# Bucket counting with two scratch rows and unrolled trips, and row centering split into parts with the squares moved to ScalarE

A Trainium2 kernel in raw Bass, reviewed for correctness before it was run.

## The reference

~~~python
import numpy as np
import jax
import jax.numpy as jnp
def _softmax(x, axis=-1):
    return jax.nn.softmax(x, axis=axis)
def _gelu(x):
    return jax.nn.gelu(x, approximate=True)
def _silu(x):
    return jax.nn.silu(x)
def _sigmoid(x):
    return jax.nn.sigmoid(x)
def _layernorm(x, axis=-1, eps=1e-05):
    m = jnp.mean(x, axis=axis, keepdims=True)
    v = jnp.var(x, axis=axis, keepdims=True)
    return (x - m) / jnp.sqrt(v + eps)
def _scatter_add(tgt, idx, src, axis=0):
    return tgt.at[idx].add(src)
def _segment_sum(src, seg, n):
    return jax.ops.segment_sum(src, seg, n)
kernel_name = 'mk_gnn_preln_d4_gnn_r8_97339c'
def setup_inputs(seed: int=0):
    np.random.seed(seed)
    _w = jnp.asarray
    def _rec_inputs():
        import jax
        import jax.numpy as jnp
        _gk = jax.random.key(seed)
        x = -0.000202 + 1 * jax.random.normal(jax.random.fold_in(_gk, 1), (6250, 128), jnp.float32)
        _s = jax.random.randint(jax.random.fold_in(_gk, 2), (50000,), 0, 6250, jnp.int32)
        _d = jax.random.randint(jax.random.fold_in(_gk, 3), (50000,), 0, 6250, jnp.int32)
        _loop = jnp.arange(6250, dtype=jnp.int32)
        src = jnp.concatenate([_s, _d, _loop])
        dst = jnp.concatenate([_d, _s, _loop])
        _o = jnp.argsort(dst, stable=True)
        src = src[_o]
        dst = dst[_o]
        edge_attr_4 = 0.000735704 + 1.0001 * jax.random.normal(jax.random.fold_in(_gk, 11), (106250, 4), jnp.float32)
        return (x, src, dst, edge_attr_4)
    x, src, dst, edge_attr_4 = _rec_inputs()
    def _L0_gnn_setup():
        import jax, jax.numpy as jnp
        import numpy as np
        N_NODES = 6250
        N_EDGES = 62500
        D_FEAT = 128
        key = jax.random.key(seed)
        k1, k2 = jax.random.split(key)
        x = jax.random.normal(k1, (N_NODES, D_FEAT), dtype=jnp.float32)
        edge_index = jax.random.randint(k2, (2, N_EDGES), 0, N_NODES, dtype=jnp.int64)
        return {'x': x, 'edge_index': edge_index}
    _L0_gnn_all = _L0_gnn_setup()
    _L0_gnn_in = {k: v for k, v in _L0_gnn_all.items() if k in ()}
    del _L0_gnn_all
    def _L1_gnn_setup():
        import jax, jax.numpy as jnp
        import numpy as np
        N = 5000
        E = 80000
        IN_DIM = 128
        HID_DIM = 128
        OUT_DIM = 128
        HEADS = 8
        DH1 = HID_DIM // HEADS
        DH2 = OUT_DIM // HEADS
        NEG_SLOPE = 0.2
        LN_EPS = 1e-05
        def gatv2_layer(x, Wl, Wr, att, bias, src, dst, heads, dh):
            n = x.shape[0]
            xl = (x @ Wl).reshape(n, heads, dh)
            xr = (x @ Wr).reshape(n, heads, dh)
            m = xl[src] + xr[dst]
            e = jnp.einsum('ehd,hd->eh', jax.nn.leaky_relu(m, NEG_SLOPE), att)
            emax = jax.ops.segment_max(e, dst, num_segments=n)
            ex = jnp.exp(e - emax[dst])
            denom = jax.ops.segment_sum(ex, dst, num_segments=n)
            alpha = ex / denom[dst]
            out = jax.ops.segment_sum(alpha[..., None] * xl[src], dst, num_segments=n)
            return out.reshape(n, heads * dh) + bias
        def layer_norm(x, g, b):
            mu = jnp.mean(x, axis=-1, keepdims=True)
            var = jnp.mean((x - mu) ** 2, axis=-1, keepdims=True)
            return (x - mu) * jax.lax.rsqrt(var + LN_EPS) * g + b
        key = jax.random.key(seed)
        ks = jax.random.split(key, 12)
        s1 = 1.0 / np.sqrt(IN_DIM)
        s2 = 1.0 / np.sqrt(HID_DIM)
        return {'x': jax.random.normal(ks[0], (N, IN_DIM), jnp.float32), 'edge_idx': jax.random.randint(ks[1], (2, E), 0, N), 'Wl1': jax.random.normal(ks[2], (IN_DIM, HEADS * DH1), jnp.float32) * s1, 'Wr1': jax.random.normal(ks[3], (IN_DIM, HEADS * DH1), jnp.float32) * s1, 'att1': jax.random.normal(ks[4], (HEADS, DH1), jnp.float32) * s2, 'b1': jnp.zeros((HEADS * DH1,), jnp.float32), 'g1': jnp.ones((HID_DIM,), jnp.float32), 'be1': jnp.zeros((HID_DIM,), jnp.float32), 'Wl2': jax.random.normal(ks[5], (HID_DIM, HEADS * DH2), jnp.float32) * s2, 'Wr2': jax.random.normal(ks[6], (HID_DIM, HEADS * DH2), jnp.float32) * s2, 'att2': jax.random.normal(ks[7], (HEADS, DH2), jnp.float32) * s2, 'b2': jnp.zeros((HEADS * DH2,), jnp.float32), 'g2': jnp.ones((OUT_DIM,), jnp.float32), 'be2': jnp.zeros((OUT_DIM,), jnp.float32)}
    _L1_gnn_all = _L1_gnn_setup()
    _L1_gnn_in = {k: v for k, v in _L1_gnn_all.items() if k in ('Wl1', 'Wr1', 'att1', 'b1', 'g1', 'be1', 'Wl2', 'Wr2', 'att2', 'b2', 'g2', 'be2')}
    del _L1_gnn_all
    def _L2_gnn_setup():
        import jax, jax.numpy as jnp
        import numpy as np
        N, E, DIN, DOUT = (6250, 78125, 128, 128)
        def gcn_conv(x, W, b, src, dst, n):
            loops = jnp.arange(n, dtype=src.dtype)
            src2 = jnp.concatenate([src, loops])
            dst2 = jnp.concatenate([dst, loops])
            ones = jnp.ones(src2.shape[0], dtype=x.dtype)
            deg = jax.ops.segment_sum(ones, dst2, num_segments=n)
            dinv = jnp.where(deg > 0, jax.lax.rsqrt(deg), 0.0)
            norm = dinv[src2] * dinv[dst2]
            h = x @ W
            msgs = h[src2] * norm[:, None]
            out = jax.ops.segment_sum(msgs, dst2, num_segments=n)
            return out + b
        key = jax.random.key(seed)
        k = jax.random.split(key, 4)
        x = jax.random.normal(k[0], (N, DIN), dtype=jnp.float32)
        edge_index = jax.random.randint(k[1], (2, E), 0, N, dtype=jnp.int32)
        s = 1.0 / np.sqrt(DIN)
        W_fwd = jax.random.uniform(k[2], (DIN, DOUT), jnp.float32, -s, s)
        W_bwd = jax.random.uniform(k[3], (DIN, DOUT), jnp.float32, -s, s)
        b_fwd = jnp.zeros((DOUT,), jnp.float32)
        b_bwd = jnp.zeros((DOUT,), jnp.float32)
        return {'x': x, 'edge_index': edge_index, 'W_fwd': W_fwd, 'b_fwd': b_fwd, 'W_bwd': W_bwd, 'b_bwd': b_bwd}
    _L2_gnn_all = _L2_gnn_setup()
    _L2_gnn_in = {k: v for k, v in _L2_gnn_all.items() if k in ('W_fwd', 'b_fwd', 'W_bwd', 'b_bwd')}
    del _L2_gnn_all
    def _L3_gnn_setup():
        import jax, jax.numpy as jnp
        import numpy as np
        N_NODES = 12500
        N_EDGES = 80000
        IN_DIM = 128
        OUT_DIM = 128
        EDGE_DIM = 4
        N_GROUPS = 8
        EPS = 1e-05
        def group_norm(h, gamma, beta):
            E, C = h.shape
            hg = h.reshape(E, N_GROUPS, C // N_GROUPS)
            mean = jnp.mean(hg, axis=-1, keepdims=True)
            var = jnp.mean(jnp.square(hg - mean), axis=-1, keepdims=True)
            hg = (hg - mean) * jax.lax.rsqrt(var + EPS)
            return hg.reshape(E, C) * gamma + beta
        key = jax.random.key(seed)
        ks = jax.random.split(key, 9)
        x = jax.random.normal(ks[0], (N_NODES, IN_DIM), dtype=jnp.float32)
        edge_index = jax.random.randint(ks[1], (2, N_EDGES), 0, N_NODES, dtype=jnp.int64)
        edge_attr = jax.random.normal(ks[2], (N_EDGES, EDGE_DIM), dtype=jnp.float32)
        d_in = 2 * IN_DIM + EDGE_DIM
        W1 = jax.random.uniform(ks[3], (d_in, OUT_DIM), jnp.float32, -1, 1) / np.sqrt(d_in)
        b1 = jax.random.uniform(ks[4], (OUT_DIM,), jnp.float32, -1, 1) / np.sqrt(d_in)
        W2 = jax.random.uniform(ks[5], (OUT_DIM, OUT_DIM), jnp.float32, -1, 1) / np.sqrt(OUT_DIM)
        b2 = jax.random.uniform(ks[6], (OUT_DIM,), jnp.float32, -1, 1) / np.sqrt(OUT_DIM)
        gn_gamma = jnp.ones((OUT_DIM,), jnp.float32)
        gn_beta = jnp.zeros((OUT_DIM,), jnp.float32)
        return {'x': x, 'edge_index': edge_index, 'edge_attr': edge_attr, 'W1': W1, 'b1': b1, 'gn_gamma': gn_gamma, 'gn_beta': gn_beta, 'W2': W2, 'b2': b2}
    _L3_gnn_all = _L3_gnn_setup()
    _L3_gnn_in = {k: v for k, v in _L3_gnn_all.items() if k in ('W1', 'b1', 'gn_gamma', 'gn_beta', 'W2', 'b2')}
    del _L3_gnn_all
    return {'x': x, 'src': src, 'dst': dst, 'edge_attr_4': edge_attr_4, 'L1_gnn_Wl1': _L1_gnn_in['Wl1'], 'L1_gnn_Wr1': _L1_gnn_in['Wr1'], 'L1_gnn_att1': _L1_gnn_in['att1'], 'L1_gnn_b1': _L1_gnn_in['b1'], 'L1_gnn_g1': _L1_gnn_in['g1'], 'L1_gnn_be1': _L1_gnn_in['be1'], 'L1_gnn_Wl2': _L1_gnn_in['Wl2'], 'L1_gnn_Wr2': _L1_gnn_in['Wr2'], 'L1_gnn_att2': _L1_gnn_in['att2'], 'L1_gnn_b2': _L1_gnn_in['b2'], 'L1_gnn_g2': _L1_gnn_in['g2'], 'L1_gnn_be2': _L1_gnn_in['be2'], 'L2_gnn_W_fwd': _L2_gnn_in['W_fwd'], 'L2_gnn_b_fwd': _L2_gnn_in['b_fwd'], 'L2_gnn_W_bwd': _L2_gnn_in['W_bwd'], 'L2_gnn_b_bwd': _L2_gnn_in['b_bwd'], 'L3_gnn_W1': _L3_gnn_in['W1'], 'L3_gnn_b1': _L3_gnn_in['b1'], 'L3_gnn_gn_gamma': _L3_gnn_in['gn_gamma'], 'L3_gnn_gn_beta': _L3_gnn_in['gn_beta'], 'L3_gnn_W2': _L3_gnn_in['W2'], 'L3_gnn_b2': _L3_gnn_in['b2']}
def reference(x, src, dst, edge_attr_4, L1_gnn_Wl1, L1_gnn_Wr1, L1_gnn_att1, L1_gnn_b1, L1_gnn_g1, L1_gnn_be1, L1_gnn_Wl2, L1_gnn_Wr2, L1_gnn_att2, L1_gnn_b2, L1_gnn_g2, L1_gnn_be2, L2_gnn_W_fwd, L2_gnn_b_fwd, L2_gnn_W_bwd, L2_gnn_b_bwd, L3_gnn_W1, L3_gnn_b1, L3_gnn_gn_gamma, L3_gnn_gn_beta, L3_gnn_W2, L3_gnn_b2):
    import jax
    import jax.numpy as jnp
    def _L0_gnn_ref(x, edge_index):
        import jax, jax.numpy as jnp
        import numpy as np
        N_NODES = 6250
        N_EDGES = 62500
        D_FEAT = 128
        row, col = (edge_index[0], edge_index[1])
        messages = jnp.take(x, row, axis=0)
        out = jax.ops.segment_sum(messages, col, num_segments=x.shape[0])
        return out
    def _L1_gnn_ref(x, edge_idx, Wl1, Wr1, att1, b1, g1, be1, Wl2, Wr2, att2, b2, g2, be2):
        import jax, jax.numpy as jnp
        import numpy as np
        N = 5000
        E = 80000
        IN_DIM = 128
        HID_DIM = 128
        OUT_DIM = 128
        HEADS = 8
        DH1 = HID_DIM // HEADS
        DH2 = OUT_DIM // HEADS
        NEG_SLOPE = 0.2
        LN_EPS = 1e-05
        def gatv2_layer(x, Wl, Wr, att, bias, src, dst, heads, dh):
            n = x.shape[0]
            xl = (x @ Wl).reshape(n, heads, dh)
            xr = (x @ Wr).reshape(n, heads, dh)
            m = xl[src] + xr[dst]
            e = jnp.einsum('ehd,hd->eh', jax.nn.leaky_relu(m, NEG_SLOPE), att)
            emax = jax.ops.segment_max(e, dst, num_segments=n)
            ex = jnp.exp(e - emax[dst])
            denom = jax.ops.segment_sum(ex, dst, num_segments=n)
            alpha = ex / denom[dst]
            out = jax.ops.segment_sum(alpha[..., None] * xl[src], dst, num_segments=n)
            return out.reshape(n, heads * dh) + bias
        def layer_norm(x, g, b):
            mu = jnp.mean(x, axis=-1, keepdims=True)
            var = jnp.mean((x - mu) ** 2, axis=-1, keepdims=True)
            return (x - mu) * jax.lax.rsqrt(var + LN_EPS) * g + b
        src, dst = (edge_idx[0], edge_idx[1])
        h = gatv2_layer(x, Wl1, Wr1, att1, b1, src, dst, HEADS, DH1)
        h = layer_norm(jax.nn.relu(h), g1, be1)
        h = gatv2_layer(h, Wl2, Wr2, att2, b2, src, dst, HEADS, DH2)
        h = layer_norm(jax.nn.relu(h), g2, be2)
        return h
    def _L2_gnn_ref(x, edge_index, W_fwd, b_fwd, W_bwd, b_bwd):
        import jax, jax.numpy as jnp
        import numpy as np
        N, E, DIN, DOUT = (6250, 78125, 128, 128)
        def gcn_conv(x, W, b, src, dst, n):
            loops = jnp.arange(n, dtype=src.dtype)
            src2 = jnp.concatenate([src, loops])
            dst2 = jnp.concatenate([dst, loops])
            ones = jnp.ones(src2.shape[0], dtype=x.dtype)
            deg = jax.ops.segment_sum(ones, dst2, num_segments=n)
            dinv = jnp.where(deg > 0, jax.lax.rsqrt(deg), 0.0)
            norm = dinv[src2] * dinv[dst2]
            h = x @ W
            msgs = h[src2] * norm[:, None]
            out = jax.ops.segment_sum(msgs, dst2, num_segments=n)
            return out + b
        src, dst = (edge_index[0], edge_index[1])
        n = x.shape[0]
        x_forward = gcn_conv(x, W_fwd, b_fwd, src, dst, n)
        x_backward = gcn_conv(x, W_bwd, b_bwd, dst, src, n)
        return jax.nn.relu(x_forward + x_backward)
    def _L3_gnn_ref(x, edge_index, edge_attr, W1, b1, gn_gamma, gn_beta, W2, b2):
        import jax, jax.numpy as jnp
        import numpy as np
        N_NODES = 12500
        N_EDGES = 80000
        IN_DIM = 128
        OUT_DIM = 128
        EDGE_DIM = 4
        N_GROUPS = 8
        EPS = 1e-05
        def group_norm(h, gamma, beta):
            E, C = h.shape
            hg = h.reshape(E, N_GROUPS, C // N_GROUPS)
            mean = jnp.mean(hg, axis=-1, keepdims=True)
            var = jnp.mean(jnp.square(hg - mean), axis=-1, keepdims=True)
            hg = (hg - mean) * jax.lax.rsqrt(var + EPS)
            return hg.reshape(E, C) * gamma + beta
        src, dst = (edge_index[0], edge_index[1])
        feat = jnp.concatenate([x[dst], x[src], edge_attr], axis=-1)
        h = feat @ W1 + b1
        h = group_norm(h, gn_gamma, gn_beta)
        h = jax.nn.silu(h)
        messages = h @ W2 + b2
        out = jax.ops.segment_sum(messages, dst, num_segments=x.shape[0])
        count = jax.ops.segment_sum(jnp.ones((messages.shape[0], 1), x.dtype), dst, num_segments=x.shape[0])
        return out / jnp.maximum(count, 1.0)
    edge_index = jnp.stack([src, dst])
    h = jnp.maximum(_layernorm(x, axis=-1), 0.0)
    x = x + _L0_gnn_ref(h, edge_index)
    h = jnp.maximum(_layernorm(x, axis=-1), 0.0)
    x = x + _L1_gnn_ref(h, edge_index, L1_gnn_Wl1, L1_gnn_Wr1, L1_gnn_att1, L1_gnn_b1, L1_gnn_g1, L1_gnn_be1, L1_gnn_Wl2, L1_gnn_Wr2, L1_gnn_att2, L1_gnn_b2, L1_gnn_g2, L1_gnn_be2)
    h = jnp.maximum(_layernorm(x, axis=-1), 0.0)
    x = x + _L2_gnn_ref(h, edge_index, L2_gnn_W_fwd, L2_gnn_b_fwd, L2_gnn_W_bwd, L2_gnn_b_bwd)
    h = jnp.maximum(_layernorm(x, axis=-1), 0.0)
    x = x + _L3_gnn_ref(h, edge_index, edge_attr_4, L3_gnn_W1, L3_gnn_b1, L3_gnn_gn_gamma, L3_gnn_gn_beta, L3_gnn_W2, L3_gnn_b2)
    return x
_drawn_inputs = setup_inputs
def setup_inputs(seed=0):
    import zlib
    import numpy as np
    out = dict(_drawn_inputs(seed))
    spreads = {'L1_gnn_b1': (0.0, 0.1),
     'L1_gnn_g1': (1.0, 0.572),
     'L1_gnn_be1': (0.0, 0.462),
     'L1_gnn_b2': (0.0, 0.4),
     'L1_gnn_g2': (1.0, 0.566),
     'L1_gnn_be2': (0.0, 0.606),
     'L2_gnn_b_fwd': (0.0, 0.8),
     'L2_gnn_b_bwd': (0.0, 0.8),
     'L3_gnn_gn_gamma': (1.0, 0.6),
     'L3_gnn_gn_beta': (0.0, 0.8)}
    factors = {'edge_attr_4': 8.0,
     'L1_gnn_Wr1': 8.0,
     'L1_gnn_att1': 5.011,
     'L1_gnn_Wr2': 8.0,
     'L1_gnn_att2': 8.0,
     'L3_gnn_b1': 8.0,
     'L3_gnn_b2': 8.0}
    for name, (base, spread) in spreads.items():
        noise = np.random.default_rng([zlib.crc32(name.encode()), seed]).standard_normal(out[name].shape)
        drawn = base * np.exp(spread * noise) if base else spread * noise
        out[name] = jnp.asarray(drawn.astype(out[name].dtype))
    for name, factor in factors.items():
        out[name] = (out[name] * factor).astype(out[name].dtype)
    return out
~~~

## The kernel before

This version passed the check below.

Parts that the change does not touch are left out, as marked.

~~~python
from contextlib import ExitStack
import concourse.bass as bass
from concourse import mybir
F32 = mybir.dt.float32
I32 = mybir.dt.int32
BF16 = mybir.dt.bfloat16
ALU = mybir.AluOpType
ACT = mybir.ActivationFunctionType
AX = mybir.AxisListType.X
P = 128
N = 6250
F = 128
E = 106250
NBLK = -(-N // P)
NPAD = NBLK * P
G = 4
GE = G * P
NG = (E + NBLK * (GE - 1)) // GE
U = 8
R = 4
NCOL = 832
LASTP = E // NCOL
LASTC = E - LASTP * NCOL
NBUK = NBLK + 1
EPAD = P * NCOL + P * 5
PADT = 8191
H = 8
D = F // H
HD = D + 1
EPS = 1e-5
SLOPE = 0.2
BIG = 1e30
STEPB = float(2 ** 96)
HC = NCOL // (NG // R)
PADR = 5
VECS = ("L1_gnn_att1 L1_gnn_b1 L1_gnn_g1 L1_gnn_be1 L1_gnn_att2 L1_gnn_b2 L1_gnn_g2 L1_gnn_be2 "
        "L2_gnn_b_fwd L2_gnn_b_bwd L3_gnn_b1 L3_gnn_gn_gamma L3_gnn_gn_beta L3_gnn_b2").split()
NVEC = len(VECS)
NWEIGHT = 9 + G + NVEC
NEWTON = 12
PARTS = 7
PBLK = NBLK // PARTS
NU = NG // U
# ... lines 44 to 64 left out
class Chain:
    def __init__(self, eng, sem):
        self.eng, self.sem, self.done, self.turns = eng, sem, 0, None
    def __call__(self, ins):
        ins.then_inc(self.sem, 1)
        self.done += 1
        self.eng.wait_ge(self.sem, self.done if self.turns is None else self.turns + self.done)
    def enter(self, i, per):
        self.turns = i * per
    def leave(self, n, per):
        self.turns = None
        self.done += (n - 1) * per
def build(nc, a, out):
    with ExitStack() as ctx:
        def sb(name, shape, dt=F32):
            return ctx.enter_context(nc.sbuf_tensor(name, shape, dt))
        def ps(name, shape, dt=F32):
            return ctx.enter_context(nc.psum_tensor(name, shape, dt))
        def sem(name):
            return ctx.enter_context(nc.semaphore(name))
        def dram(name, shape, dt=F32):
            return nc.dram_tensor(name, shape, dt, kind="Internal").ap()
# ... lines 87 to 154 left out
        half = NBLK * F // 2
        own_parts = [part.bitcast(BF16).rearrange("p (b f) -> p b f", f=F) for part in (
            xr_flat[:, 0:half], xr_flat[:, half:], h_flat[:, (U // 2 + 2) * GE:(U // 2 + 2) * GE + half])]
        own = acc[:, :, :].rearrange("p b f -> p (b f)")[:, 0:NBLK * F].rearrange("p (b f) -> p b f", f=F)
        hs = sb("hs", [P, R, F])
        hs_t = sb("hs_t", [P, R, F])
        gmax = sb("gmax", [P, 2, H])
        gseen = sb("gseen", [P, 2, G])
        gtile = sb("gtile", [P, 2, G, H])
        newmax = sb("newmax", [P, 2, H])
        max_parts = sb("max_parts", [P, 2, 3, H], BF16)
        max_rest = sb("max_rest", [P, 2, H])
        last_parts = sb("last_parts", [P, 2, 3, G * (H + 1)], BF16)
        drop = sb("drop", [P, 2, H])
        factor = sb("factor", [P, 2, H])
        shifted = sb("shifted", [P, 2, G, H])
        bank = [ps(f"bank{k}", [P, 512]) for k in range(8)]
        (consts_pool, weights_in, x_in, edges_in, edges_set, dst_copied, pads_set, pads_out, v, counts_ready,
         prefix_ready, prefix_used, group_step, group_mm, groups_ready, rank_done, hist_hot, hist_mm, scattered,
         table_set, hs_ready, turned, turned_sb, mult, mult_used, tick_mark, onehot_ready, tloc_ready, agg_ready,
         acc_ready, var_ready, sqrt_ready, final_set, stored) = [sem(n) for n in (
             "consts_pool weights_in x_in edges_in edges_set dst_copied pads_set pads_out v counts_ready "
             "prefix_ready prefix_used group_step group_mm groups_ready rank_done hist_hot hist_mm scattered "
             "table_set hs_ready turned turned_sb mult mult_used tick_mark onehot_ready tloc_ready agg_ready "
             "acc_ready var_ready sqrt_ready final_set stored").split()]
        (keys_ready, turned_hot, turned_hot_sb, spread, sum_used, score_step, score_turned, score_sb,
         seg_step, seg_turned, max_ready, max_step, max_spread, shift_step, factor_ready, weight_ready,
         weighted_ready, acc_step) = [sem(n) for n in (
             "keys_ready turned_hot turned_hot_sb spread sum_used score_step score_turned score_sb "
             "seg_step seg_turned max_ready max_step max_spread shift_step factor_ready weight_ready "
             "weighted_ready acc_step").split()]
        (own_rest, own_part, last_part, last_left, max_part, max_left, hot_wide, ident_ready) = [sem(n) for n in (
             "own_rest own_part last_part last_left max_part max_left hot_wide ident_ready").split()]
        (win_free, attr_set, w_centered, var_step, newton_step, squared, norm_step, activated, attr_free, out_step) = [sem(n) for n in (
             "win_free attr_set w_centered var_step newton_step squared norm_step activated attr_free out_step").split()]
        (next_in, order_counted, order_summed, order_known, sort_step, sort_padded, sort_loaded, sort_counted,
         sort_prefixed, sort_ranked, sort_window, sort_edges_out, sort_attr_out) = [sem(n) for n in (
             "next_in order_counted order_summed order_known sort_step sort_padded sort_loaded sort_counted "
             "sort_prefixed sort_ranked sort_window sort_edges_out sort_attr_out").split()]
        table_out = [sem(f"table_out{q}") for q in range(6)]
        attr_in = [sem(f"attr_in{u}") for u in range(R)]
        rec_in = [sem(f"rec_in{u}") for u in range(U)]
        rows_in = [sem(f"rows_in{u}") for u in range(U)]
        block = ctx.enter_context(nc.Block())
        flat = tab[:, :, :].rearrange("p b f -> p (b f)")
        area, place = [0], [flat]
        def ring(*shape):
            size = 1
            for n in shape:
                size *= n
            part = place[0][:, area[0]:area[0] + size]
            area[0] += size
            return part.rearrange("p (u n) -> p u n", u=shape[0])
        hot_t = ring(R, GE // 2).bitcast(BF16)
        both = ring(1, GE)
        weighted = ring(2, G * H * HD)
        score = ring(R, G * 32)
        steps = ring(2, G * 32)
        turned_rows = ring(2, 2 * P)
        fence = ring(2, P + 2)
        running = ring(2, P)
        at_last = ring(2, P)
        last_rest = ring(2, G * (H + 1))
        assert area[0] <= NBLK * F
        area[0], place[0] = 0, flat
        ring(R, GE // 2)
        centered = ring(R, GE)
        square = ring(2, GE)
        silu = ring(2, GE)
        attr = ring(R, G * 32)
        attr_t = ring(2, P)
# ... lines 226 to 230 left out
        attr_win = flat[:, 4 * P:4 * P + 4 * HC].rearrange("p (c k) -> p c k", k=4)
        counts_ps, prefix_ps, hist_ps = bank[0][:, 0:NBUK], bank[1][:, 0:NBUK], bank[6][:, 0:NBLK]
        bank_b = [bank[k][:, 0:GE // 2].bitcast(BF16) for k in range(2)]
        agg = bank[7][:, 0:H * HD]
        def vec(name):
            return vecs[:, VECS.index(name), :]
        def per_block(row):
            return row.unsqueeze(1).broadcast_to([P, NBLK, F])
        def per_feature(col):
            return col.unsqueeze(2).broadcast_to([P, NBLK, F])
        @block.sync
        def _(sp):
# ... lines 243 to 252 left out
            sp.dma_start(next_first[0:LASTP, :], a["edges"][0:LASTP * NCOL + 1, 0:2][NCOL::NCOL, :]
                         ).then_inc(next_in, 16)
            sp.dma_start(edge_in[0:LASTP, :, :], a["edges"][0:LASTP * NCOL, :].rearrange("(p c) k -> p c k", c=NCOL)
                         ).then_inc(edges_in, 16)
            sp.dma_start(edge_in[LASTP:LASTP + 1, 0:LASTC, :],
                         a["edges"][LASTP * NCOL:E, :].unsqueeze(0)).then_inc(edges_in, 16)
            sp.dma_start(x[:, 0:NBLK - 1, :], a["x"][0:(NBLK - 1) * P, :].rearrange("(b p) f -> p b f", p=P)
                         ).then_inc(x_in, 16)
# ... lines 261 to 270 left out
            def load_unsorted():
                sp.wait_ge(sort_padded, 1)
                for to, of in ((sort_edges, a["edges"]), (sort_attr, a["edge_attr_4"])):
                    sp.dma_start(to[0:LASTP, :, :], of[0:LASTP * NCOL, :].rearrange("(p c) k -> p c k", c=NCOL)
                                 ).then_inc(sort_loaded, 16)
                    sp.dma_start(to[LASTP:LASTP + 1, 0:LASTC, :], of[LASTP * NCOL:E, :].unsqueeze(0)
                                 ).then_inc(sort_loaded, 16)
                sp.wait_ge(sort_edges_out, 16 * NCOL)
                sp.wait_ge(sort_attr_out, 16 * NCOL)
                for to, of in zip((sort_edges, sort_attr), half_sorted):
                    sp.dma_start(to, of.rearrange("(p c) k -> p c k", c=NCOL)).then_inc(sort_loaded, 16)
                sp.wait_ge(sort_edges_out, 2 * 16 * NCOL)
                sp.wait_ge(sort_attr_out, 2 * 16 * NCOL)
            sp.wait_ge(order_known, 1)
            unsorted = sp.value_load(disorder_i[0:1, 0:1], min_val=0, max_val=E)
            with sp.If(unsorted > 0):
# ... lines 287 to 291 left out
            def store_table(q, staged, projection=None):
                if projection is None:
                    sp.wait_ge(table_set, 1)
                for part in range(PARTS):
                    if projection is not None:
                        sp.wait_ge(mult_used, projection * NBLK + (part + 1) * PBLK)
                    blocks = slice(part * PBLK, (part + 1) * PBLK)
                    sp.dma_start(table[q].rearrange("(b p) f -> p b f", p=P)[:, blocks, :], staged[:, blocks, :]
# ... lines 300 to 327 left out
            for part in range(PARTS):
                sp.wait_ge(final_set, part + 1)
                first, last = part * PBLK, min((part + 1) * PBLK, NBLK - 1)
                sp.dma_start(out[first * P:last * P, :].rearrange("(b p) f -> p b f", p=P), x[:, first:last, :]
                             ).then_inc(stored, 16)
            sp.dma_start(out[(NBLK - 1) * P:N, :], x[0:N - (NBLK - 1) * P, NBLK - 1, :]).then_inc(stored, 16)
            sp.wait_ge(stored, 16 * (PARTS + 1))
        @block.gpsimd
        def _(pool):
# ... lines 337 to 346 left out
            def scatter_sorted():
                for digit, (edges_to, attr_to) in enumerate((half_sorted, (edges_by[0], attr_by_dst))):
                    pool.wait_ge(sort_ranked, digit + 1)
                    with pool.Fori(0, NCOL // HC) as turn:
# ... lines 351 to 354 left out
                        nc.gpsimd.tensor_copy(attr_win[:, :, :], sort_attr[:, cols, :]).then_inc(sort_window, 1)
                        pool.wait_ge(sort_window, 3 * done + 3)
                        pool.sem_inc(tick_mark, 1)
                        for c in range(HC):
                            place = bass.IndirectOffsetOnAxis(pos_win[:, c:c + 1], 0)
                            pool.indirect_dma_start(edges_to, place, rec_win[:, c, :], None).then_inc(sort_edges_out, 16)
                            pool.indirect_dma_start(attr_to, place, attr_win[:, c, :], None).then_inc(sort_attr_out, 16)
                        pool.wait_ge(sort_edges_out, 16 * HC * (done + 1))
                        pool.wait_ge(sort_attr_out, 16 * HC * (done + 1))
                        pool.sem_inc(tick_mark, 1)
            pool.wait_ge(order_known, 1)
            unsorted = pool.value_load(disorder_i[0:1, 0:1], min_val=0, max_val=E)
            with pool.If(unsorted > 0):
# ... lines 368 to 383 left out
            def gathers(q, gathered_end, beside=None):
                pool.wait_ge(table_out[q], 16 * PARTS)
                def tick(at):
                    turn = q * (NG // U) + at.turn
# ... lines 388 to 391 left out
                        pool.indirect_dma_start(
                            rows[:, at.slot, t, 0:F], None, table[q],
                            bass.IndirectOffsetOnAxis(rec[:, at.slot, t, gathered_end:gathered_end + 1], 0)
                        ).then_inc(rows_in[at.slot], 16)
                    if beside is not None:
                        beside(q, at)
                ticks(pool, NG, 0, tick)
            gathers(0, 0)
            gathers(1, 0, scatter_columns)
            gathers(2, 0, scatter_columns)
            gathers(3, 0)
            gathers(4, 1)
            gathers(5, 0)
        @block.vector
        def _(dve):
            chain = Chain(dve, v)
            chain(dve.memset(edge_in[96:P, :, 0], PADT))
            chain(dve.memset(edge_in[96:P, :, 1], 0))
            chain(dve.memset(pad_rows[:, :, :, :], 0))
            chain(dve.memset(pad_rows[:, 0, :, 1], PADT))
            chain(dve.memset(pad_rows[:, 1, :, 0], PADT))
            chain(dve.memset(pad_attr[:, :, :], 0.0))
            chain(dve.memset(w_attr[:, :, :], 0.0))
            chain(dve.memset(x[0:P, NBLK - 1, :], 0.0))
            chain(dve.memset(next_first[:, :], PADT))
            dve.sem_inc(pads_set, 1)
            chain(dve.memset(rows[:, :, :, F:F + 1], 1.0))
            chain(dve.memset(ones_row[:, :], 1.0))
            chain(dve.memset(bbase[:, :], 0.0))
            def count_buckets(end):
                chain(dve.tensor_scalar(key_i[:, :], edge_in[:, :, end], 7, None, ALU.arith_shift_right))
                chain(dve.tensor_copy(key[:, :], key_i[:, :]))
                chain(dve.tensor_scalar(key[:, :], key[:, :], float(NBLK), None, ALU.min))
                with dve.Fori(0, NBUK) as b:
                    chain.enter(b, 1)
                    chain(dve.tensor_scalar(hot[:, :], key[:, :], iota_n[:, bass.ds(b, 1)], 0.0,
                                            ALU.is_equal, ALU.add, accum_out=cnt[:, bass.ds(b, 1)]))
                chain.leave(NBUK, 1)
                dve.sem_inc(counts_ready, 1)
            def group_table(k):
                dve.wait_ge(prefix_ready, k + 1)
                chain(dve.tensor_copy(btot[:, :], counts_ps))
                if k == 0:
                    chain(dve.tensor_scalar(btot[:, 0:1], btot[:, 0:1], -float(P * NCOL - E), None, ALU.add))
                if k == 1:
                    chain(dve.tensor_tensor_scan(bincl[:, :], ones_row[:, 0:NBUK], btot[:, :], 0.0, ALU.mult, ALU.add))
                    chain(dve.tensor_tensor(bincl[:, :], bincl[:, :], btot[:, :], ALU.subtract))
                    chain(dve.scalar_tensor_tensor(out=bbase[:, 0:NBUK], in0=bincl[:, :], scalar=-1.0, in1=prefix_ps,
                                                   op0=ALU.add, op1=ALU.add))
                dve.sem_inc(prefix_used, 1)
                chain(dve.tensor_scalar(bgrp_i[:, :], btot[:, :], float(GE - 1), None, ALU.add))
                chain(dve.tensor_scalar(bgrp_i[:, :], bgrp_i[:, :], GE.bit_length() - 1, None, ALU.arith_shift_right))
                chain(dve.tensor_copy(bgrp[:, :], bgrp_i[:, :]))
                chain(dve.tensor_tensor_scan(bend[:, :], ones_row[:, 0:NBUK], bgrp[:, :], 0.0, ALU.mult, ALU.add))
                chain(dve.scalar_tensor_tensor(out=bdelta[:, :], in0=bgrp[:, :], scalar=-float(GE), in1=btot[:, :],
                                               op0=ALU.mult, op1=ALU.add))
                dve.sem_inc(group_step, 1)
                dve.wait_ge(group_mm, 2 * k + 1)
                chain(dve.tensor_copy(bend_t[0:NBUK, :], bank[2][0:NBUK, 0:P]))
                chain(dve.tensor_copy(bdelta_t[0:NBUK, :], bank[3][0:NBUK, 0:P]))
                chain(dve.tensor_scalar(past[0:NBLK, :], iota_g[0:NBLK, :], bend_t[0:NBLK, 0:1], None, ALU.is_ge))
                dve.sem_inc(group_step, 1)
                dve.wait_ge(group_mm, 2 * k + 2)
                chain(dve.tensor_scalar(gblk_i[k][:, :], bank[2][:, 0:NG], float(NBLK - 1), None, ALU.min))
                chain(dve.tensor_scalar(gbase[k][:, :], bank[2][:, 0:NG], float(NBLK - 1), float(P), ALU.min, ALU.mult))
                chain(dve.scalar_tensor_tensor(out=gstart[:, :], in0=iota_g[:, :], scalar=float(GE),
                                               in1=bank[3][:, 0:NG], op0=ALU.mult, op1=ALU.add))
                chain(dve.tensor_scalar(gstart_i[k][:, :], gstart[:, :], float(E), None, ALU.min))
                dve.sem_inc(groups_ready, 1)
            centered_count = [0]
            def center_rows(src):
                chain(dve.tensor_reduce(stat[:, 0, :], src, AX, ALU.add))
                chain(dve.tensor_scalar(stat[:, 1, :], stat[:, 0, :], 1.0 / F, None, ALU.mult))
                chain(dve.tensor_tensor(h[:, :, :], src, per_feature(stat[:, 1, :]), ALU.subtract))
                chain(dve.tensor_tensor(tab[:, :, :], h[:, :, :], h[:, :, :], ALU.mult))
                chain(dve.tensor_reduce(stat[:, 0, :], tab[:, :, :], AX, ALU.add))
                chain(dve.tensor_scalar(stat[:, 1, :], stat[:, 0, :], 1.0 / F, EPS, ALU.mult, ALU.add))
                dve.sem_inc(var_ready, 1)
                centered_count[0] += 1
                dve.wait_ge(sqrt_ready, centered_count[0])
                chain(dve.reciprocal(stat[:, 2, :], stat[:, 0, :]))
            def target_place(q, k, at, end):
                turn = q * (NG // U) + at.turn
                dve.wait_ge(rec_in[at.slot], 16 * (turn + 1))
                wait(dve, agg_ready, q * NG + at.g - U + 1)
                dve.tensor_scalar(tloc[:, at.slot, :], rec[:, at.slot, :, end], gbase[k][:, bass.ds(at.g, 1)], None,
                                  ALU.subtract).then_inc(tloc_ready, 1)
            def one_hot(q, at):
                dve.wait_ge(tloc_ready, q * NG + at.g + 1)
                dve.tensor_tensor(onehot[:, at.slot, :, :], iota_n[:, :].unsqueeze(1).broadcast_to([P, G, P]),
                                  tloc[:, at.slot, :].unsqueeze(2).broadcast_to([P, G, P]), ALU.is_equal
                                  ).then_inc(onehot_ready, 1)
            def one_hot_b(q, at):
                dve.wait_ge(tloc_ready, q * NG + at.g + 1)
                dve.tensor_tensor(onehot_b[:, at.slot, :, :], iota_n[:, :].unsqueeze(1).broadcast_to([P, G, P]),
                                  tloc[:, at.slot, :].unsqueeze(2).broadcast_to([P, G, P]), ALU.is_equal
                                  ).then_inc(onehot_ready, 1)
            def add_sums(q, k, at, width):
                blk = dve.value_load(gblk_i[k][0:1, bass.ds(at.g, 1)], min_val=0, max_val=NBLK - 1)
                dve.wait_ge(agg_ready, q * NG + at.g + 1)
                wait(dve, acc_ready, q * NG + at.g)
                dve.tensor_tensor(acc[:, bass.ds(blk, 1), 0:width], acc[:, bass.ds(blk, 1), 0:width],
                                  agg[:, 0:width].unsqueeze(1), ALU.add).then_inc(acc_ready, 1)
            def sum_pass(q, k, end, extra=None):
                width = F + 1
                def tick(at):
                    if at.within(NG):
                        target_place(q, k, at, end)
                        one_hot(q, at)
                        if extra is not None and at.short == 0:
# ... lines 502 to 508 left out
            dve.wait_ge(edges_in, 32)
            dve.wait_ge(next_in, 16)
            def count_disorder():
                chain(dve.tensor_scalar(key[:, :], edge_in[:, :, 0], float(PADT), float(PADT), ALU.is_equal, ALU.mult))
                chain(dve.tensor_copy(lo[:, :], edge_in[:, :, 1]))
                chain(dve.tensor_tensor(key[:, :], key[:, :], lo[:, :], ALU.max))
# ... lines 515 to 518 left out
                dve.sem_inc(order_counted, 1)
                dve.wait_ge(order_summed, 1)
                chain(dve.tensor_copy(disorder_i[:, :], bank[2][:, 0:1]))
                dve.sem_inc(order_known, 1)
            def rank_by_digits():
# ... lines 524 to 528 left out
                for digit in range(2):
                    dve.wait_ge(sort_loaded, 16 * (4, 6)[digit])
                    step(dve.tensor_scalar(key_i[:, :], sort_edges[:, :, 1], (P - 1, 7)[digit], None,
                                           (ALU.bitwise_and, ALU.arith_shift_right)[digit]))
# ... lines 533 to 574 left out
            def sort_turn(turn):
# ... lines 576 to 578 left out
                done = 4 * turn
                dve.tensor_scalar(hot[:, :], key[:, :], bucket, None, ALU.is_equal).then_inc(rank_done, 1)
                dve.wait_ge(rank_done, done + 1)
                dve.tensor_tensor_scan(pos[:, :], ones_row[:, :], hot[:, :], bbase[:, bass.ds(turn, 1)],
                                       ALU.mult, ALU.add).then_inc(rank_done, 1)
                dve.wait_ge(rank_done, done + 2)
                dve.tensor_tensor(hot[:, :], hot[:, :], pos[:, :], ALU.mult).then_inc(rank_done, 1)
                dve.wait_ge(rank_done, done + 3)
                dve.tensor_tensor(rank[:, :], rank[:, :], hot[:, :], ALU.add).then_inc(rank_done, 1)
                dve.wait_ge(rank_done, done + 4)
                wait(dve, hist_mm, turn)
                cols = bass.ds(turn * HC, HC)
# ... lines 591 to 602 left out
            def project(j, prepare, finish):
                def tick(at):
                    if at.within(NBLK):
                        wait(dve, turned, j * NBLK + at.g - R + 1)
                        prepare(hs[:, at.short, :], bass.ds(at.g, 1)).then_inc(hs_ready, 1)
                    b = at.back(2)
                    if b.within(NBLK):
                        dve.wait_ge(mult, j * NBLK + b.g + 1)
                        finish(bank[2 + b.slot % 2], bass.ds(b.g, 1)).then_inc(mult_used, 1)
                ticks(dve, NBLK, 2, tick)
                dve.wait_ge(mult_used, (j + 1) * NBLK)
# ... lines 614 to 621 left out
            def split_own():
                dve.sem_inc(own_rest, 1)
                done = 2 * PARTS * splits[0]
                for part in range(PARTS):
                    blocks = slice(part * PBLK, (part + 1) * PBLK)
                    dve.wait_ge(own_part, done + part + 1)
                    dve.tensor_tensor(own[:, blocks, :], own[:, blocks, :], own_parts[0][:, blocks, :], ALU.subtract
                                      ).then_inc(own_rest, 1)
                for part in range(PARTS):
                    blocks = slice(part * PBLK, (part + 1) * PBLK)
                    dve.wait_ge(own_part, done + PARTS + part + 1)
                    chain(dve.tensor_tensor(own_parts[2][:, blocks, :], own[:, blocks, :], own_parts[1][:, blocks, :],
                                            ALU.subtract))
                splits[0] += 1
            def attention_pass(q, layer):
                a0 = (q - 1) * NG
                att = vec(f"L1_gnn_att{layer}")
                split_own()
                dve.wait_ge(table_out[q], 16 * PARTS)
                chain(dve.memset(acc[:, :, :], 0.0))
                chain(dve.memset(nmax[:, :, :], -BIG))
# ... lines 643 to 646 left out
                chain(dve.memset(fence[:, :, P:P + 1], -1.0))
                def tiles(part):
                    return part.rearrange("p (t c) -> p t c", t=G)
                tile_max = bank[5][:, P:P + 16 * G].rearrange("p (t c) -> p t c", t=G)
# ... lines 651 to 677 left out
                def node_max_5(at, blk):
# ... lines 679 to 681 left out
                    dve.tensor_tensor(drop[:, o:o + 1, :], nmax[:, bass.ds(blk, 1), :], newmax[:, o:o + 1, :],
                                      ALU.subtract).then_inc(max_step, 1)
                def node_max_6(at, blk):
                    o, c = at.slot % 2, 6 * (a0 + at.g)
# ... lines 686 to 698 left out
                def times_att(at):
                    dve.wait_ge(score_step, 3 * (a0 + at.g) + 1)
                    dve.tensor_tensor(tiles(both[:, 0, :]), tiles(both[:, 0, :]),
                                      att.unsqueeze(1).broadcast_to([P, G, F]), ALU.mult).then_inc(score_step, 1)
                def head_sums(at):
                    o = at.slot % 2
# ... lines 705 to 708 left out
                def segment_1(at):
                    o = at.slot % 2
                    dve.wait_ge(score_sb, a0 + at.g + 1)
                    dve.tensor_tensor(fence[:, o, 1:P], turned_rows[:, o, 0:P - 1], turned_rows[:, o, 1:P],
                                      ALU.subtract).then_inc(seg_step, 1)
                def segment_2(at):
                    o = at.slot % 2
# ... lines 716 to 726 left out
                def last_rest_1(at):
                    o = at.slot % 2
                    dve.wait_ge(last_part, 2 * (a0 + at.g) + 1)
                    dve.tensor_tensor(tiles(last_rest[:, o, :]), last_turned, tiles(last_parts[:, o, 0, :]),
                                      ALU.subtract).then_inc(last_left, 1)
                def last_rest_2(at):
                    o = at.slot % 2
                    dve.wait_ge(last_part, 2 * (a0 + at.g) + 2)
                    dve.tensor_tensor(last_parts[:, o, 2, :], last_rest[:, o, :], last_parts[:, o, 1, :],
                                      ALU.subtract).then_inc(last_left, 1)
                def max_rest_1(at):
                    o = at.slot % 2
# ... lines 739 to 879 left out
            def mlp_pass(q):
                a0 = 2 * NG
                split_own()
                dve.wait_ge(table_out[q], 16 * PARTS)
                chain(dve.memset(acc[:, :, :], 0.0))
                chain(dve.memset(attr, 0.0))
                dve.sem_inc(attr_set, 1)
                def heads(part):
                    return part.rearrange("p (n d) -> p n d", d=D)
                def per_head(col):
                    return col.unsqueeze(2).broadcast_to([P, G * H, D])
                def tiles(part):
                    return part.rearrange("p (t c) -> p t c", t=G)
                def add_rows(at):
# ... lines 894 to 979 left out
            def with_bias(psum, b):
                return dve.scalar_tensor_tensor(out=h[:, b, :], in0=vec("L3_gnn_b2").unsqueeze(1), scalar=deg_in[:, b],
                                                in1=psum[:, 0:F].unsqueeze(1), op0=ALU.mult, op1=ALU.add)
            center_rows(x[:, :, :])
            chain(dve.tensor_scalar(dinv[:, 0, :], deg_in[:, :], 1.0, None, ALU.add))
# ... lines 985 to 992 left out
            dve.wait_ge(acc_ready, 4 * NG)
            dve.wait_ge(table_out[3], 16 * PARTS)
            gcn_side(tab[:, :, :], 0)
            dve.wait_ge(table_out[4], 16 * PARTS)
            chain(dve.tensor_tensor(tab[:, :, :], tab[:, :, :], per_block(vec("L2_gnn_b_fwd")), ALU.add))
            chain(dve.memset(acc[:, :, :], 0.0))
            sum_pass(4, 1, 0)
            dve.wait_ge(acc_ready, 5 * NG)
            gcn_side(xr[:, :, :], 1)
            chain(dve.tensor_tensor(xr[:, :, :], xr[:, :, :], per_block(vec("L2_gnn_b_bwd")), ALU.add))
            chain(dve.tensor_tensor(xr[:, :, :], xr[:, :, :], tab[:, :, :], ALU.add))
            chain(dve.scalar_tensor_tensor(out=x[:, :, :], in0=xr[:, :, :], scalar=0.0, in1=x[:, :, :],
                                           op0=ALU.max, op1=ALU.add))
            def center_weights(w, n):
                chain(dve.tensor_reduce(mean[:, 0:n], w, AX, ALU.add))
                chain(dve.tensor_scalar(mean[:, 0:n], mean[:, 0:n], 1.0 / D, None, ALU.mult))
                chain(dve.tensor_tensor(w, w, mean[:, 0:n].unsqueeze(2).broadcast_to([P, n, D]), ALU.subtract))
            center_weights(w_pair[:, 3, :].rearrange("p (n d) -> p n d", d=D), 2 * H)
            center_weights(w_attr[:, :, :].rearrange("p t (n d) -> p (t n) d", d=D), G * H)
            center_weights(vec("L3_gnn_b1").rearrange("p (n d) -> p n d", d=D), H)
            dve.sem_inc(w_centered, 1)
            center_rows(x[:, :, :])
            project(3, relu_scaled, mlp_tables)
            mlp_pass(5)
            chain(dve.tensor_scalar(rcount[:, :], deg_in[:, :], 1.0, None, ALU.max))
            chain(dve.reciprocal(rcount[:, :], rcount[:, :]))
            project(4, sums_as_is, with_bias)
            for part in range(PARTS):
                blocks = slice(part * PBLK, (part + 1) * PBLK)
                chain(dve.tensor_tensor(h[:, blocks, :], h[:, blocks, :],
                                        rcount[:, blocks].unsqueeze(2).broadcast_to([P, PBLK, F]), ALU.mult))
                chain(dve.tensor_tensor(x[:, blocks, :], x[:, blocks, :], h[:, blocks, :], ALU.add))
                dve.sem_inc(final_set, 1)
        @block.scalar
        def _(act):
            def sqrt_rows(nth):
                act.wait_ge(var_ready, nth)
                nc.scalar.activation(stat[:, 0, :], stat[:, 1, :], ACT.Sqrt).then_inc(sqrt_ready, 1)
            def turn_rows(j):
                def tick(at):
                    act.wait_ge(turned, j * NBLK + at.g + 1)
                    wait(act, mult, j * NBLK + at.g - R + 1)
                    nc.scalar.copy(hs_t[:, at.short, :], bank[at.slot % 2][:, 0:F]).then_inc(turned_sb, 1)
                ticks(act, NBLK, 0, tick)
            def split_own(nth):
                done = (PARTS + 1) * nth
                for i in range(2):
                    for part in range(PARTS):
                        blocks = slice(part * PBLK, (part + 1) * PBLK)
                        act.wait_ge(own_rest, done + 1 + i * (part + 1))
                        nc.scalar.copy(own_parts[i][:, blocks, :], own[:, blocks, :]).then_inc(own_part, 1)
            def wide_hot(q, at):
                a0 = {1: 0, 2: NG, 5: 2 * NG}[q]
                wait(act, agg_ready, q * NG + at.g - 1)
                act.wait_ge(onehot_ready, q * NG + at.g + 1)
                nc.scalar.copy(onehot_f[:, at.slot % 2, :, :], onehot_b[:, at.slot, :, :]).then_inc(hot_wide, 1)
            def attention_pass(q):
                a0 = (q - 1) * NG
                def hot(at):
                    o = at.slot % 2
                    act.wait_ge(turned_hot, a0 + at.g + 1)
                    wait(act, max_spread, a0 + at.g - R + 1)
                    nc.scalar.copy(hot_t[:, at.short, :], bank_b[o]).then_inc(turned_hot_sb, 1)
                def factors(at):
                    o = at.slot % 2
                    act.wait_ge(max_step, 6 * (a0 + at.g) + 5)
                    wait(act, acc_step, a0 + at.g - 1)
                    nc.scalar.activation(factor[:, o, :], drop[:, o, :], ACT.Exp).then_inc(factor_ready, 1)
                def weights(at):
                    o = at.slot % 2
# ... lines 1063 to 1162 left out
        def _(pe):
            pe.wait_ge(consts_pool, 5)
            pe.wait_ge(ident_ready, 1)
            pe.wait_ge(order_counted, 1)
            nc.tensor.matmul(bank[2][:, 0:1], ones[:, :], disorder[:, :], start=True, stop=True).then_inc(order_summed, 1)
            pe.wait_ge(order_known, 1)
            unsorted = pe.value_load(disorder_i[0:1, 0:1], min_val=0, max_val=E)
            with pe.If(unsorted > 0):
                for digit in range(2):
                    pe.wait_ge(sort_counted, digit + 1)
                    nc.tensor.matmul(bank[0][:, 0:P], ones[:, :], digit_cnt, start=True, stop=True)
                    nc.tensor.matmul(bank[1][:, 0:P], tri[:, :], digit_cnt, start=True, stop=True
                                     ).then_inc(sort_prefixed, 1)
            def prefixes(k):
                pe.wait_ge(counts_ready, k + 1)
                wait(pe, prefix_used, k)
                nc.tensor.matmul(counts_ps, ones[:, :], cnt[:, :], start=True, stop=True)
                nc.tensor.matmul(prefix_ps, tri[:, :], cnt[:, :], start=True, stop=True).then_inc(prefix_ready, 1)
            def group_sums(k):
                pe.wait_ge(group_step, 2 * k + 1)
                nc.tensor.transpose(bank[2][0:NBUK, 0:P], bend[:, :], ident[:, :])
                nc.tensor.transpose(bank[3][0:NBUK, 0:P], bdelta[:, :], ident[:, :]).then_inc(group_mm, 1)
                pe.wait_ge(group_step, 2 * k + 2)
                nc.tensor.matmul(bank[2][:, 0:NG], ones[0:NBLK, :], past[0:NBLK, :], start=True, stop=True)
# ... lines 1187 to 1360 left out
INPUTS = ["x", "edge_attr_4", "L1_gnn_Wl1", "L1_gnn_Wr1", "L1_gnn_Wl2", "L1_gnn_Wr2", "L2_gnn_W_fwd", "L2_gnn_W_bwd",
          "L3_gnn_W1", "L3_gnn_W2"] + VECS
def kernel(**inputs):
# ... lines 1364 to 1369 left out
    given = {name: nc.dram_tensor(f"in_{name}", array.shape, mybir.dt.from_np(array.dtype), kind="ExternalInput").ap()
             for name, array in arrays.items()}
    out = nc.dram_tensor("out", (N, F), F32, kind="ExternalOutput").ap()
# ... lines 1373 to 1376 left out
~~~

## The change

The change shortens two serial stretches on VectorE. Bucket counting runs ten buckets per loop trip and alternates its throwaway output between `hot` and `pos`, so each count waits only for the count two places back. `center_rows` subtracts the mean in seven parts. ScalarE squares each part into `tab` as it arrives, and VectorE then sums the squared parts, so the two engines overlap.

~~~diff
--- before.py
+++ after.py
@@ -186,11 +186,11 @@
         (own_rest, own_part, last_part, last_left, max_part, max_left, hot_wide, ident_ready) = [sem(n) for n in (
              "own_rest own_part last_part last_left max_part max_left hot_wide ident_ready").split()]
         (win_free, attr_set, w_centered, var_step, newton_step, squared, norm_step, activated, attr_free, out_step) = [sem(n) for n in (
              "win_free attr_set w_centered var_step newton_step squared norm_step activated attr_free out_step").split()]
-        (next_in, order_counted, order_summed, order_known, sort_step, sort_padded, sort_loaded, sort_counted,
+        (bucket_counted, part_centered, part_squared, next_in, order_counted, order_summed, order_known, sort_step, sort_padded, sort_loaded, sort_counted,
          sort_prefixed, sort_ranked, sort_window, sort_edges_out, sort_attr_out) = [sem(n) for n in (
-             "next_in order_counted order_summed order_known sort_step sort_padded sort_loaded sort_counted "
+             "bucket_counted part_centered part_squared next_in order_counted order_summed order_known sort_step sort_padded sort_loaded sort_counted "
              "sort_prefixed sort_ranked sort_window sort_edges_out sort_attr_out").split()]
         table_out = [sem(f"table_out{q}") for q in range(6)]
         attr_in = [sem(f"attr_in{u}") for u in range(R)]
         rec_in = [sem(f"rec_in{u}") for u in range(U)]
@@ -421,13 +421,19 @@
             def count_buckets(end):
                 chain(dve.tensor_scalar(key_i[:, :], edge_in[:, :, end], 7, None, ALU.arith_shift_right))
                 chain(dve.tensor_copy(key[:, :], key_i[:, :]))
                 chain(dve.tensor_scalar(key[:, :], key[:, :], float(NBLK), None, ALU.min))
-                with dve.Fori(0, NBUK) as b:
-                    chain.enter(b, 1)
-                    chain(dve.tensor_scalar(hot[:, :], key[:, :], iota_n[:, bass.ds(b, 1)], 0.0,
-                                            ALU.is_equal, ALU.add, accum_out=cnt[:, bass.ds(b, 1)]))
-                chain.leave(NBUK, 1)
+                done = (1 - end) * NBUK
+                def ten_buckets(turn):
+                    for i in range(10):
+                        b = turn * 10 + i
+                        wait(dve, bucket_counted, done + b - 1)
+                        dve.tensor_scalar((hot, pos)[i % 2], key[:, :], iota_n[:, bass.ds(b, 1)], 0.0, ALU.is_equal,
+                                          ALU.add, accum_out=cnt[:, bass.ds(b, 1)]).then_inc(bucket_counted, 1)
+                ten_buckets(0)
+                with dve.Fori(1, NBUK // 10) as turn:
+                    ten_buckets(turn)
+                dve.wait_ge(bucket_counted, (2 - end) * NBUK)
                 dve.sem_inc(counts_ready, 1)
             def group_table(k):
                 dve.wait_ge(prefix_ready, k + 1)
                 chain(dve.tensor_copy(btot[:, :], counts_ps))
@@ -458,14 +464,22 @@
                                                in1=bank[3][:, 0:NG], op0=ALU.mult, op1=ALU.add))
                 chain(dve.tensor_scalar(gstart_i[k][:, :], gstart[:, :], float(E), None, ALU.min))
                 dve.sem_inc(groups_ready, 1)
             centered_count = [0]
+            nth_centered = [0]
             def center_rows(src):
                 chain(dve.tensor_reduce(stat[:, 0, :], src, AX, ALU.add))
                 chain(dve.tensor_scalar(stat[:, 1, :], stat[:, 0, :], 1.0 / F, None, ALU.mult))
-                chain(dve.tensor_tensor(h[:, :, :], src, per_feature(stat[:, 1, :]), ALU.subtract))
-                chain(dve.tensor_tensor(tab[:, :, :], h[:, :, :], h[:, :, :], ALU.mult))
-                chain(dve.tensor_reduce(stat[:, 0, :], tab[:, :, :], AX, ALU.add))
+                for part in range(PARTS):
+                    blocks = slice(part * PBLK, (part + 1) * PBLK)
+                    dve.tensor_tensor(h[:, blocks, :], src[:, blocks, :],
+                                      stat[:, 1, blocks].unsqueeze(2).broadcast_to([P, PBLK, F]), ALU.subtract
+                                      ).then_inc(part_centered, 1)
+                for part in range(PARTS):
+                    blocks = slice(part * PBLK, (part + 1) * PBLK)
+                    dve.wait_ge(part_squared, PARTS * nth_centered[0] + part + 1)
+                    chain(dve.tensor_reduce(stat[:, 0, blocks], tab[:, blocks, :], AX, ALU.add))
+                nth_centered[0] += 1
                 chain(dve.tensor_scalar(stat[:, 1, :], stat[:, 0, :], 1.0 / F, EPS, ALU.mult, ALU.add))
                 dve.sem_inc(var_ready, 1)
                 centered_count[0] += 1
                 dve.wait_ge(sqrt_ready, centered_count[0])
@@ -1024,9 +1038,17 @@
                 chain(dve.tensor_tensor(x[:, blocks, :], x[:, blocks, :], h[:, blocks, :], ALU.add))
                 dve.sem_inc(final_set, 1)
         @block.scalar
         def _(act):
+            squared_rows = [0]
+            def square_rows():
+                for part in range(PARTS):
+                    blocks = slice(part * PBLK, (part + 1) * PBLK)
+                    act.wait_ge(part_centered, PARTS * squared_rows[0] + part + 1)
+                    nc.scalar.activation(tab[:, blocks, :], h[:, blocks, :], ACT.Square).then_inc(part_squared, 1)
+                squared_rows[0] += 1
             def sqrt_rows(nth):
+                square_rows()
                 act.wait_ge(var_ready, nth)
                 nc.scalar.activation(stat[:, 0, :], stat[:, 1, :], ACT.Sqrt).then_inc(sqrt_ready, 1)
             def turn_rows(j):
                 def tick(at):
~~~

## The check

The check is the build for the chip, then a run in the instruction-level simulator with its race detector on. The run must end, and the outputs must be finite and agree with the reference within bounds. The ways it can end:

A. it passes
B. a data race: two accesses to the same memory (SBUF, PSUM or DRAM) that nothing orders, a PSUM bank conflict among them
C. a semaphore race: a wait that different increments can meet, or an increment or clear that is not ordered with a wait and can change what the wait sees
D. deadlock or hang: instructions wait on each other for ever, whether the build finds the cycle, the simulator stops, or the run times out
E. NaN or inf turns up in an output or on the way
F. wrong values: finite, but they differ from the reference by more than the check allows
G. a read of memory that was never written or still holds another tile's data, or an access out of bounds
H. the build refuses the kernel: no space, an operand or instruction that the hardware rules do not allow, or a check of the builder such as low-precision accumulation
I. the chip stops the program with an error

## The review, before the run

**Bucket counts, semaphore arithmetic.** NBLK = 49 and NBUK = 50, so `NBUK // 10` is 5. The peeled trip covers buckets 0 to 9 and `Fori(1, 5)` covers 10 to 49, so each column of `cnt` is written once. The pads with target 0 are subtracted under `k == 0`, so `end = 1` is counted first. `done` is then 0 and later 50, and the closing waits are 50 and 100. That matches 50 increments per call.

**`hot` and `pos` reuse.** Bucket b writes the same scratch row as b-2. `wait(dve, bucket_counted, done + b - 1)` demands b-1 increments, which are counts 0 to b-2. At b = 10 it waits for 9, which includes count 8, the last writer of `hot`. At b = 0 and 1 of the first call the values are -1 and 0. The unchanged code passes such values to `wait` in its early trips, so the helper must skip them. All increments come from one in-order engine.

**`cnt`.** Neighbouring counts write different columns. PE reads `cnt` only after `counts_ready`, which follows the full wait. The second call's overwrite is placed as before.

**`pos` as scratch.** `sort_turn` uses it together with `key`, `hot`, `rank` and `bbase`, at full NCOL width, so it is disjoint from `key`. Its first later write follows the wait for 100. Its declaration is not shown.

**`(hot, pos)[i % 2]` without `[:, :]`.** Other uses slice these names. If they are views of a larger array, the operand is an ordinary access pattern, like `attr` in `dve.memset(attr, 0.0)`. If they are raw tensor handles, the builder might refuse them. This place deserves the least trust.

**`center_rows`, `h`.** The seven subtracts write disjoint blocks, and `stat[:, 1, :]` is complete through `chain`. ScalarE waits for `PARTS * squared_rows[0] + part + 1` before reading block group `part`. An in-place `src` also holds, because each subtract overwrites only the part that it reads, and so does a `src` equal to `tab`, because part p is overwritten only after subtract p has finished.

**`tab`.** The writer moves from VectorE to ScalarE. Everything that VectorE had waited for before its old write still precedes `part_centered`, so earlier table DMAs and ring users stay ordered through that semaphore. VectorE reads a part only after `part_squared` reaches 7n + part + 1. ScalarE may be writing the next part, but at other addresses.

**`stat`.** Rewriting `stat[:, 1, :]` comes after all seven `part_squared` waits. Each implies its subtract has finished, so no subtract still reads the mean. The pieces of `stat[:, 0, blocks]` are chained before the variance step. The same path orders later VectorE reads of `h`, which matters because the Trainium skill's VectorE page says the pipeline drain does not protect same-engine read-after-write.

**Call counts and deadlock.** ScalarE calls `square_rows` once per `sqrt_rows`, and VectorE adds 7 per `center_rows`. The separate `nth_centered` keeps the count right even if `centered_count` also advances for the degree square root near `dinv`. That root has its own operand, while the root in `sqrt_rows` works only on `stat`, so it is unlikely to call it. ScalarE already had to reach `sqrt_rows` before VectorE could leave `center_rows`, so no new cycle appears.

**Shapes and bounds.** 7 parts of 7 blocks cover all 49. The largest dynamic column is 49 of 50. `turn * 10 + i` is the same sort of register expression as `turn * HC`.

**Resources.** Three semaphores join 109 and make 112, under the 256 on the core, of which some are reserved. No PSUM bank is touched.

**Numerics.** `ACT.Square` replaces an fp32 product; the Trainium skill's ScalarE activations page gives it a budget of 1 ULP. The padded rows of `x` are zeroed and the epsilon is still added, so the square root stays finite.

**`Chain`.** Its count is built from the calls actually made, so fewer chained steps stay consistent.

Chances: A 78%, B 5%, C 2%, D 4%, E 1%, F 2%, G 1%, H 6%, I 1%.

Forecast: A

## The result

The version passed the check.

## Which parts matter

Each of these was run through the same check:

- the change without its part at lines 425 to 429 (from `with dve.Fori(0, NBUK) as b:`) of the kernel before: passed the check
- the change without its part at lines 465 to 467 (from `chain(dve.tensor_tensor(h[:, :, :], src, per_feature(stat[:, 1, :]), A`) of the kernel before: deadlocked ("DeadlockException: Deadlock detected! / simulate(): machine quiescent with 31 timeline(s) still parked — deadlock: /   core 0 I-118: parked on SemWait { wait: SyncWait { sync_type: semaphore, id: 119, ant_name: Some("table_set"), wait_mode: sem_ge_imm, wait_value: Some(1), wait_reg: None }, receive_overhead_ns: 0 }")
- the change without its part at lines 1028 to 1029 (from `def sqrt_rows(nth):`) of the kernel before: deadlocked ("DeadlockException: Deadlock detected! / simulate(): machine quiescent with 24 timeline(s) still parked — deadlock: /   core 0 I-118: parked on SemWait { wait: SyncWait { sync_type: semaphore, id: 119, ant_name: Some("table_set"), wait_mode: sem_ge_imm, wait_value: Some(1), wait_reg: None }, receive_overhead_ns: 0 }")

## Why

The runs with a part left out split the change in two. The bucket-count part stands alone: without it the kernel still passes. The centering part on VectorE and the squaring part on ScalarE are a pair: with either one missing, the kernel deadlocks.

**The pair.** In the full change the order is as follows.
- VectorE subtracts seven parts, with `.then_inc(part_centered, 1)` on each.
- In `sqrt_rows`, ScalarE runs `square_rows()` first and squares part by part, with `.then_inc(part_squared, 1)`.
- VectorE reduces each part after its wait on `part_squared`, then raises `var_ready`.
- ScalarE passes `act.wait_ge(var_ready, nth)` and takes the root.
- VectorE passes `dve.wait_ge(sqrt_ready, centered_count[0])`.

Without the VectorE part, nothing raises `part_centered`. ScalarE stops in `square_rows`, before its Sqrt. VectorE, already past `var_ready`, stops later at its `sqrt_ready` wait. Without the ScalarE part, nothing raises `part_squared`. VectorE stops at its first part, before `dve.sem_inc(var_ready, 1)`, and ScalarE stops at `var_ready`.

Both messages name a wait on `table_set`. The printed code has such a wait in `store_table`, further downstream, so it reads as a victim of the stall. Lines around it are left out.

**Counts.** Each call adds 7 to both semaphores, and the waits are 7n + part + 1 with n counted separately on each engine. Adding to n inside the part loop would have asked for values that never come (not run).

**`h`, `tab` and `stat`.** ScalarE reads a part of `h` only after that part's subtract has completed. VectorE reads a part of `tab` only after its square has completed. VectorE does not wait on its own subtracts. Their completion reaches it through `part_squared`, which also protects the later rewrite of `stat[:, 1, :]` and later reads of `h`. The write of `tab` moved to ScalarE, but it still follows every wait VectorE had passed before its first subtract. Dropping the wait on `part_centered` or on `part_squared` would leave a cross-engine access unordered (not run).

**Bucket counts.** NBUK is 50, so the peeled trip plus `Fori(1, NBUK // 10)` gives 10 + 4 × 10 counts. Bucket b shares its scratch row with b-2. The line `wait(dve, bucket_counted, done + b - 1)` asks for b-1 increments in the call, which covers counts 0 to b-2. At b = 10 that is 9, up to count 8, the last writer of that row. One less would leave two writes of the row that no wait orders (not run).

The call for `end = 1` must come first, since `done = (1 - end) * NBUK` is then 0. In the other order, bucket 0 would wait for 49 increments that nothing has made. The full wait for 50 or 100 precedes `counts_ready`, so PE reads a finished `cnt`.

**Operands.** The unsliced `(hot, pos)[i % 2]` was accepted by the build.

**Not settled.** The input setup sorts the edges by `dst`, so the `unsorted > 0` branch may not have been taken, and how it would meet the new use of `pos` is not shown. The declarations of `hot` and `pos`, the `wait` helper and several callers are left out. No timing is shown, so the runs do not say that the change is faster.

## On a chip

The squares now come from ScalarE's table evaluation, which the Trainium skill's ScalarE activations page lists with a 1 ULP generation budget for square. The simulator pass does not show the bits a chip would give. Nothing shown is a run on a chip.

## The review in hindsight

The forecast was right. The deciding step was tracing both directions of the new handshake: "VectorE reads a part only after `part_squared` reaches 7n + part + 1", together with the remark that each such wait implies its subtract has finished. The left-out-part runs fit this, since removing either end deadlocks. The bucket arithmetic was also worked out with numbers, and nothing in the result contradicts it.

The place named as deserving the least trust, `(hot, pos)[i % 2]`, was closed only by the run, because the declarations are not shown.

One real gap: on the order of accesses to `pos` outside the counts the review checked only "Its first later write follows the wait for 100". It did not ask what might use `pos` before the first count, such as the `unsorted > 0` branch.

## What to carry to other kernels

When a step moves to another engine, treat the signal and the wait as one edit: here each half without the other deadlocked, and the message named a third semaphore. Look for a waited semaphore that nothing increments, not only at the wait the tool prints. When a serial chain is relaxed to two alternating scratch buffers, check with numbers that the wait covers the last writer of the same buffer, and its readers if it has any, across the loop's edge and the second call.
